# A change to a kernel

A Trainium2 kernel in raw Bass. Each change is traced through the code before it is run; then its result is given, and at the end why.

## The inputs

From the reference program:

~~~python
kernel_name = 'mk_conv_preact_d1_conv_nchw192_ee3bb5'
~~~

The reference program's inputs, by name, type and shape:

~~~text
x: float32 [8, 192, 128, 128]
L0_conv_Wi: float32 [64, 192]
L0_conv_bi: float32 [64]
L0_conv_W_ih: float32 [192, 64]
L0_conv_W_hh: float32 [192, 64]
L0_conv_b_ih: float32 [192]
L0_conv_b_hh: float32 [192]
L0_conv_Wo: float32 [192, 64]
L0_conv_bo: float32 [192]
~~~

## The kernel

This version passes the check below. Parts that the changes do not touch are left out, as marked.

~~~python
import concourse.bass as bass
from concourse import mybir
from contextlib import ExitStack
def gru_scan_2d_kernel(nc: bass.Bass, x, wi_t, bi, w_ih_t, w_hh_t, b_ih, b_hh, wo_t, bo,
                       avg_part, sel_low, sel_high_a, sel_high_b, out):
    fp32 = mybir.dt.float32
    ALU = mybir.AluOpType
    ACT = mybir.ActivationFunctionType
    B, C, HH, WW = x.shape
    D = wi_t.shape[1]
    P = 128
    EPS = 1e-5
    PX = HH * WW
    PAIRS = B // 2
    T = WW
    N2 = 2 * HH
    HALF = WW // 2
    TILE = 512
    ROWS = TILE // WW
    TILES = PX // TILE
    XW = 3 * TILE
    BW = 16
    NB = WW // BW
    CLOW = P
    CHIGH = C - CLOW
    SPART = C * PX // P
    CHUNK = 768
    CPI = SPART // CHUNK
    CHUNKS = 2 * CPI
    BNF = CHUNK // 2
    NSTAT = 2 * CPI
    PRO = SPART // XW
    N_WEIGHT_LOADS = 6 + 2 * (5 + 3 * 4)
    WSLOTS = 9
    PSLOTS = 4
    SXS = 6
    XPS = 3
    XFS = 3
    TSLOTS = 10
    assert 2 * CHUNKS == T and CHIGH == D == 64 and HH == WW == P
    x_px = x.rearrange("b c h w -> b c (h w)")
    out_px = out.rearrange("b c h w -> b c (h w)")
    x_flat = x.rearrange("b c h w -> b (c h w)").rearrange("b (p m) -> b p m", p=P)
    seq_next = nc.dram_tensor("seq_next", [P, NB, HH, BW], fp32).ap()
    hsum_last = [nc.dram_tensor(f"hsum_last{i}", [P, NB, HH, BW], fp32).ap() for i in range(2)]
    SIDE_BY_SIDE = T // 2
    S_GROUPS, S_MEANS, S_CHANNELS, S_DEVIATION, S_WEIGHTS, S_BIAS = (64, 65), 66, 67, 68, 69, 70
    PROJECT_FROM = 71
    project_at = {PROJECT_FROM + 7 * m // 4: m for m in range(TILES)}
    project_tile = [j if k == 0 else TILES - 1 - j for j in reversed(range(TILES // 2)) for k in range(2)]
    UNITS = 3 * TILES
    finish_tile_of = [j if k == 0 else TILES - 1 - j for j in range(TILES // 2) for k in range(2)]
    unit_at = {}
    for t in range(3, T):
        u = len(unit_at)
        if t < SIDE_BY_SIDE:
            free = t % 8 > 0
        else:
            free = t > S_BIAS and (t not in project_at or u % 3 != 1)
        if u < UNITS and free:
            unit_at[t] = u
    assert len(unit_at) == UNITS and max(project_at) + 2 < T
    unit_step = {u: t for t, u in unit_at.items()}
    N_ACT = sum(1 for t in unit_at if t < SIDE_BY_SIDE)
    N_DVE = UNITS - N_ACT
# ... lines 66 to 70 left out
    SQUARES = (64, 32, 16, 0)
# ... lines 72 to 74 left out
    def square_pieces(k):
        p = SQUARES[k]
        q = SQUARES[k - 1] if k else HH
        pieces = [(slice(p // BW, q // BW), slice(p, HH))]
        if k:
            pieces.append((slice(q // BW, NB), slice(p, q)))
        return pieces
    PIECES = sum(len(square_pieces(k)) for k in range(4))
    clear_at = {}
    for k, at in ((0, 101), (1, 117), (2, 124)):
        for blocks, rows in square_pieces(k):
            step = 2 if blocks.stop - blocks.start > 1 and (rows.stop - rows.start) <= 32 else 1
            for b in range(blocks.start, blocks.stop, step):
                clear_at[at] = (k, slice(b, min(b + step, blocks.stop)), rows)
                at += 1
    clear_after = [(slice(0, 1), slice(0, HH)), (slice(1, NB), slice(0, 16))]
    CLEARS = len(clear_at) + len(clear_after)
    ctx = ExitStack()
    with ctx:
        def sb(name, shape, dt=fp32):
            return ctx.enter_context(nc.sbuf_tensor(name, shape, dt))
        def sem(name):
            return ctx.enter_context(nc.semaphore(name))
        seq = sb("seq", [P, NB, HH, BW])
        hsum = sb("hsum", [P, NB, HH, BW])
        work = sb("work", [P, WSLOTS * XW])
        y = sb("y", [P, 2, TILE])
        bn = sb("bn", [P, 2, NSTAT * 6])
        h = sb("h", [P, 2, 2, N2])
        r = sb("r", [P, 2, N2])
        z = sb("z", [P, 2, N2])
        v = sb("v", [P, 2, N2])
        wi_low = sb("wi_low", [P, D])
        wi_high = sb("wi_high", [P, P])
        wa = sb("wa", [P, D])
        wb = sb("wb", [P, D])
        wc = sb("wc", [P, P])
        wh = sb("wh", [P, 3, D])
        wx = sb("wx", [P, 3, D])
        wo_a = sb("wo_a", [P, P])
        wo_b = sb("wo_b", [P, P])
        wo_c = sb("wo_c", [P, P])
        s_avg = sb("s_avg", [P, P])
        s_low = sb("s_low", [P, P])
# ... lines 119 to 131 left out
        xp = work[:, 0:XPS * XW].rearrange("p (s k n) -> p s k n", s=XPS, k=3)
        xf = work[:, XPS * XW:(XPS + XFS) * XW].rearrange("p (s k n) -> p s k n", s=XFS, k=3)
        at = (XPS + XFS) * XW
        hs = work[:, at:at + 4 * TILE].rearrange("p (s b r w) -> p s b r w", s=2, b=NB, r=2 * ROWS)
# ... lines 136 to 139 left out
        bank = [ctx.enter_context(nc.psum_tensor(f"bank{i}", [P, TILE], fp32)) for i in range(8)]
# ... lines 141 to 145 left out
        next_ps = bank[6]
        unit_ps = bank[7]
        stat_ps = bank[6]
        w_loaded = sem("w_loaded")
        w_zeroed = sem("w_zeroed")
# ... lines 151 to 158 left out
        xp_loaded = [sem(f"xp_loaded{i}") for i in range(XPS)]
        xp_used = sem("xp_used")
        high_ready = sem("high_ready")
        staged = sem("staged")
        stage_stored = [sem(f"stage_stored{i}") for i in range(2)]
        seq_fetched = sem("seq_fetched")
        hsum_dumped = [sem(f"hsum_dumped{i}") for i in range(4)]
        hsum_cleared = sem("hsum_cleared")
        hs_loaded = [sem(f"hs_loaded{i}") for i in range(2)]
        xf_loaded = [sem(f"xf_loaded{i}") for i in range(XFS)]
        xf_stored = [sem(f"xf_stored{i}") for i in range(XFS)]
        unit_ready = sem("unit_ready")
        unit_biased = sem("unit_biased")
        unit_added = sem("unit_added")
        unit_finished = sem("unit_finished")
        xe_loaded = [sem(f"xe_loaded{i}") for i in range(TSLOTS)]
        xe_stored = [sem(f"xe_stored{i}") for i in range(TSLOTS)]
        fin_ready = sem("fin_ready")
        x_finished = sem("x_finished")
        stat_dve = sem("stat_dve")
        stat_pe = sem("stat_pe")
        stat_sd = sem("stat_sd")
        x_rn_ready = [sem(f"x_rn_ready{c}") for c in range(2)]
        x_z_ready = [sem(f"x_z_ready{c}") for c in range(2)]
        pre_r = [sem(f"pre_r{c}") for c in range(2)]
# ... lines 184 to 194 left out
        NSD = 17
        NSP = 3
        def state_before(g, t):
            return (T + 1) * g + t + 1
        def units_by_act(g, u):
            return N_ACT * (g - 1) + min(u, N_ACT)
        def units_by_dve(g, u):
            return N_DVE * (g - 1) + max(u - N_ACT, 0)
        def pair_of(view, c, t):
            j = t if t < HALF else T - 1 - t
            there_first = t < HALF
            if c == 0:
                block, k = 2 * j // BW, 2 * j % BW
                if there_first:
                    return view[:, block, :, k:k + 2]
                return view[:, block, :, k + 1:k - 1 if k else None:-1]
            if there_first:
                rows = view[:, :, 2 * j:2 * j + 2, :]
            else:
                rows = view[:, :, 2 * j + 1:2 * j - 1 if j else None:-1, :]
            return rows.rearrange("p b r w -> p r b w")
        def as_pair(buf, c):
            return buf.rearrange("p (s d) -> p s d", d=2) if c == 0 else buf.rearrange("p (d b w) -> p d b w", d=2, b=NB)
        def rows_of(i):
            first = ROWS * i
            if first < HALF:
                return slice(2 * first, 2 * (first + ROWS) - 1, 2)
            top = 2 * (T - 1 - first) + 1
            low = top - 2 * ROWS
            return slice(top, low if low >= 0 else None, -2)
        def rows_among_eight(i):
            return slice(0, 2 * ROWS - 1, 2) if ROWS * i < HALF else slice(2 * ROWS - 1, None, -2)
        def eight_rows(q):
            return slice(2 * ROWS * q, 2 * ROWS * (q + 1))
        def columns(rows, side):
            v = rows.rearrange("p b r (w s) -> p r b w s", s=2)
            return v[:, :, :, :, 0] if side == 0 else v[:, :, ::-1, ::-1, 1]
        def natural(ps, side):
            return ps.rearrange("p (r s b w) -> p r s b w", r=ROWS, s=2, b=NB)[:, :, side]
        def blocked(ps, side):
            return ps.rearrange("p (b r w s) -> p r b w s", b=NB, r=ROWS, s=2)[:, :, :, :, side]
        def half(tile, side):
            rows = tile.rearrange("p (r w) -> p r w", r=ROWS)
            rows = rows[:, :, 0:HALF] if side == 0 else rows[:, :, WW - 1:HALF - 1:-1]
            return rows.rearrange("p r (b w) -> p r b w", b=NB)
        LOW = slice(0, D)
        HIGH = slice(D, P)
        OUT_PARTS = ((0, 0, LOW, slice(0, D)), (0, 1, HIGH, slice(D, CLOW)), (1, 1, LOW, slice(0, D)),
# ... lines 243 to 245 left out
        def _(sp):
            def load_x(tile, pair, i, loaded):
                px = slice(i * TILE, (i + 1) * TILE)
                images = slice(2 * pair, 2 * pair + 2)
                sp.dma_start(tile[:, 0:2, :], x_px[images, 0:CLOW, px].rearrange("b c n -> c b n")).then_inc(loaded, 16)
                for k in range(2):
                    sp.dma_start(tile[k * D:(k + 1) * D, 2, :], x_px[2 * pair + k, CLOW:C, px]).then_inc(loaded, 16)
            def load_chunk(pair, n):
                k = CHUNKS * (pair - 1) + n
                if n >= SXS:
                    sp.wait_ge(sx_used, k - SXS + 1)
                elif pair == 1:
                    sp.wait_ge(x0_used, 3 * WSLOTS + XPS)
                else:
                    sp.wait_ge(xp_used, TILES * (pair - 1))
                src = x_flat[2 * pair + n % 2, :, n // 2 * CHUNK:(n // 2 + 1) * CHUNK]
                sp.dma_start(sx[:, k % SXS, :], src).then_inc(sx_loaded[k % SXS], 16)
            def load_next_x(pair, m):
                k = TILES * (pair - 1) + m
                if m < XPS:
                    sp.wait_ge(sx_used, CHUNKS * pair)
                else:
                    sp.wait_ge(xp_used, k - XPS + 1)
                load_x(xp[:, k % XPS], pair, project_tile[m], xp_loaded[k % XPS])
            def store_seq(pair, q):
                k = TILES // 2 * (pair - 1) + q
                sp.wait_ge(staged, 2 * (k + 1))
                rows = eight_rows(TILES // 2 - 1 - q)
                sp.dma_start(seq_next[:, :, rows, :], stage[:, k % 2]).then_inc(stage_stored[k % 2], 16)
            def fetch_seq(g, k):
                for c in range(2):
                    sp.wait_ge(x_z_ready[c], T * g + grown_at[k] + 1)
                stored = TILES // 2 * g + TILES // 2 - SQUARES[k] // (2 * ROWS)
                for a in range(2):
                    sp.wait_ge(stage_stored[a], 16 * ((stored + 1 - a) // 2))
                for blocks, rows in square_pieces(k):
                    sp.dma_start(seq[:, blocks, rows, :], seq_next[:, blocks, rows, :]).then_inc(seq_fetched, 16)
            def dump_hsum(g, k):
                for c in range(2):
                    sp.wait_ge(h_added[c], T * g + grown_at[k] + 1)
                for blocks, rows in square_pieces(k):
                    sp.dma_start(hsum_last[g % 2][:, blocks, rows, :], hsum[:, blocks, rows, :])\
                      .then_inc(hsum_dumped[k], 16)
            def load_hsum(g, q):
                k = TILES // 2 * (g - 1) + q
                if q == 0:
                    for a in range(4):
                        sp.wait_ge(hsum_dumped[a], 16 * len(square_pieces(a)) * g)
                if k >= 2:
                    sp.wait_ge(unit_ready, 6 * (k - 1))
                sp.dma_start(hs[:, k % 2], hsum_last[(g - 1) % 2][:, :, eight_rows(q), :]).then_inc(hs_loaded[k % 2], 16)
            def load_x_again(g, n):
                k = TILES * (g - 1) + n
                if k >= XFS:
                    sp.wait_ge(xf_stored[k % XFS], 96 * (k // XFS))
                i = finish_tile_of[n]
                px = slice(i * TILE, (i + 1) * TILE)
                for unit, a, lanes, channels in OUT_PARTS:
                    sp.dma_start(xf[lanes, k % XFS, unit, :], x_px[2 * (g - 1) + a, channels, px])\
                      .then_inc(xf_loaded[k % XFS], 16)
            def store_out(g, n):
                k = TILES * (g - 1) + n
                s = k % XFS
                sp.wait_ge(unit_added, units_by_act(g, 3 * (n + 1)))
                if units_by_dve(g, 3 * (n + 1)):
                    sp.wait_ge(unit_finished, units_by_dve(g, 3 * (n + 1)))
                i = finish_tile_of[n]
                px = slice(i * TILE, (i + 1) * TILE)
                for unit, a, lanes, channels in OUT_PARTS:
                    sp.dma_start(out_px[2 * (g - 1) + a, channels, px], xf[lanes, s, unit, :])\
                      .then_inc(xf_stored[s], 16)
            for j in range(PRO // 2):
# ... lines 318 to 330 left out
            for g in range(PAIRS):
                last, more = g > 0, g + 1 < PAIRS
                if more:
                    for n in range(4):
                        load_chunk(g + 1, n)
                if last:
                    dump_hsum(g - 1, 3)
                for t in range(-2, T):
                    if last and t in hsum_back_at:
                        load_hsum(g, hsum_back_at[t])
                    if last and t in out_at:
                        store_out(g, out_at[t])
                    if last and t in x_back_at:
                        load_x_again(g, x_back_at[t])
                    if more and 0 <= t < CHUNKS - 4:
                        load_chunk(g + 1, t + 4)
                    if more and t in x_next_at:
                        load_next_x(g + 1, x_next_at[t])
                    if more and t in seq_out_at:
                        store_seq(g + 1, seq_out_at[t])
                    if more and t in dump_at:
                        dump_hsum(g, dump_at[t])
                    if more and t in fetch_at:
                        fetch_seq(g, fetch_at[t])
                if more:
                    fetch_seq(g, 3)
            for i in range(TILES):
                s = i % TSLOTS
                if i < TSLOTS:
                    for c in range(2):
                        sp.wait_ge(x_z_ready[c], T * PAIRS)
                else:
                    sp.wait_ge(xe_stored[s], 48 * (i // TSLOTS))
                load_x(xe[:, s], PAIRS - 1, i, xe_loaded[s])
            for s in range(XFS):
                stored = TILES * (PAIRS - 1)
                sp.wait_ge(xf_stored[s], 96 * ((stored + XFS - 1 - s) // XFS))
        @block.gpsimd
        def _(pool):
            for weight in (wi_high, wo_a, wo_b):
                pool.memset(weight[:], 0.0)
            pool.memset(wo_c[:], 0.0).then_inc(w_zeroed, 1)
            for b in range(NB):
                pool.memset(hsum[:, b], 0.0).then_inc(hsum_cleared, 1)
            def clear(blocks, rows):
                pool.memset(hsum[:, blocks, rows, :], 0.0).then_inc(hsum_cleared, 1)
            def make_v(g, t, c):
                pool.wait_ge(z_ready[c], T * g + t + 1)
                pool.tensor_tensor(v[:, c, :], z[:, c, :], h[:, c, (t + 1) % 2, :], ALU.mult).then_inc(v_ready[c], 1)
            def add_h(g, t, c):
                pool.wait_ge(h_ready[c], state_before(g, t + 1))
                if T * g + t + c > 0:
                    pool.wait_ge(h_added[1 - c], T * g + t + c)
                px = pair_of(hsum, c, t)
                pool.tensor_tensor(px, px, as_pair(h[:, c, t % 2, :], c), ALU.add).then_inc(h_added[c], 1)
            def add_x(g, u):
                k = TILES * (g - 1) + u // 3
                biased = units_by_act(g, u) + 1
                pool.wait_ge(unit_biased, biased)
                pool.wait_ge(xf_loaded[k % XFS], 96 * (k // XFS + 1))
                to = xf[:, k % XFS, u % 3, :]
                pool.tensor_tensor(to, to, y[:, (biased - 1) % 2, :], ALU.add).then_inc(unit_added, 1)
            for g in range(PAIRS):
                if g > 0:
                    pool.wait_ge(hsum_dumped[3], 16 * len(square_pieces(3)) * g)
                    for blocks, rows in clear_after:
                        clear(blocks, rows)
                pool.wait_ge(hsum_cleared, NB + CLEARS * g)
                for t in range(T):
                    make_v(g, t, 0)
                    make_v(g, t, 1)
                    add_h(g, t, 0)
                    add_h(g, t, 1)
                    if g > 0 and t in unit_at and unit_at[t] < N_ACT:
                        add_x(g, unit_at[t])
                    if g + 1 < PAIRS and t in clear_at:
                        k, blocks, rows = clear_at[t]
                        pool.wait_ge(hsum_dumped[k], 16 * len(square_pieces(k)) * (g + 1))
                        clear(blocks, rows)
        @block.scalar
        def _(act):
            act.wait_ge(w_zeroed, 1)
            def load(dst, src):
                act.dma_start(dst, src).then_inc(w_loaded, 16)
            bo_col = bo.rearrange("(c o) -> c o", o=1)
            bi_col = bi.rearrange("(c o) -> c o", o=1)
            b_ih_col = b_ih.rearrange("(c o) -> c o", o=1)
# ... lines 418 to 424 left out
            for k in range(2):
                half = slice(k * D, (k + 1) * D)
                other = slice((1 - k) * D, (2 - k) * D)
                load(wi_high[half, other], wi_t[CLOW:C, :])
                load(wo_c[half, half], wo_t[:, CLOW:C])
                load((wo_a, wo_b)[k][half, :], wo_t[:, 0:CLOW])
                load(bi2[half, :], bi_col)
                load(bo_high[half, :], bo_col[CLOW:C, :])
                for gate in range(3):
                    of = slice(gate * D, (gate + 1) * D)
                    load(wx[half, gate, :], w_ih_t[:, of])
                    load(wh[half, gate, :], w_hh_t[:, of])
                    load(bih[half, gate:gate + 1], b_ih_col[of, :])
                    load(bhh[half, gate:gate + 1], b_hh_col[of, :])
            def deviation(g):
                act.wait_ge(stat_dve, NSD * g + 6)
                act.activation(sm[:, 1, :], sm[:, 0, :], ACT.Sqrt).then_inc(stat_sd, 1)
                act.preload_act_table(ACT.Sigmoid)
            def project_first():
                act.wait_ge(stat_dve, NSD)
                for i in range(TILES):
                    act.wait_ge(x0_used, i + 1)
                    ps = proj_ps[i % 2][:, :].rearrange("p (b r w) -> p b r w", b=NB, r=ROWS)
                    act.activation(seq[:, :, rows_of(i), :], ps, ACT.Identity, bias=bseq[:, 0:1])\
                       .then_inc(seq_written, 1)
            def project_next(pair, m):
                k = TILES * (pair - 1) + m
                s = k // 2 % 2
                act.wait_ge(xp_used, k + 1)
                if m % 2 == 0 and k >= 4:
                    act.wait_ge(stage_stored[s], 16 * (k // 4))
                ps = next_ps[:, :].rearrange("p (b r w) -> p b r w", b=NB, r=ROWS)
                act.activation(stage[:, s, :, rows_among_eight(project_tile[m]), :], ps, ACT.Identity,
                               bias=bseq[:, 0:1]).then_inc(staged, 1)
            def add_bias(g, u):
                k = units_by_act(g, u)
                act.wait_ge(unit_ready, UNITS * (g - 1) + u + 1)
                if k >= 2:
                    act.wait_ge(unit_added, k - 1)
                bias = bo_high if u % 3 == 2 else bo_low
                act.activation(y[:, k % 2, :], unit_ps[:, :], ACT.Identity, bias=bias[:, 0:1])\
                   .then_inc(unit_biased, 1)
            def gate_r(g, t, c):
                act.wait_ge(pre_r[c], T * g + t + 1)
                act.activation(r[:, c, :], rx_ps[c][:, 0:N2], ACT.Sigmoid, bias=brz[:, 0:1]).then_inc(r_ready[c], 1)
            def gate_z(g, t, c):
                act.wait_ge(pre_z[c], T * g + t + 1)
                act.activation(z[:, c, :], z_ps[c][:, 0:N2], ACT.Sigmoid, bias=brz[:, 1:2]).then_inc(z_ready[c], 1)
            def gate_n(g, t, c):
                act.wait_ge(t2_ready[c], T * g + t + 1)
                act.activation(hn_ps[c][:, 0:N2], r[:, c, :], ACT.Tanh, bias=bih[:, 2:3]).then_inc(n_ready[c], 1)
            def scan(g):
                for t in range(T):
                    gate_r(g, t, 0)
                    gate_z(g, t, 0)
                    gate_r(g, t, 1)
                    gate_n(g, t, 0)
                    gate_z(g, t, 1)
                    gate_n(g, t, 1)
                    if g > 0 and t in unit_at and unit_at[t] < N_ACT:
                        add_bias(g, unit_at[t])
                    if g + 1 < PAIRS and t == S_DEVIATION:
                        deviation(g + 1)
                    if g + 1 < PAIRS and t in project_at:
                        project_next(g + 1, project_at[t])
            def store_last(i):
                s = i % TSLOTS
                act.wait_ge(x_finished, i + 1)
                px = slice(i * TILE, (i + 1) * TILE)
                images = slice(2 * (PAIRS - 1), 2 * PAIRS)
                act.dma_start(out_px[images, 0:CLOW, px].rearrange("b c n -> c b n"), xe[:, s, 0:2, :])\
                   .then_inc(xe_stored[s], 16)
                for k in range(2):
                    act.dma_start(out_px[2 * (PAIRS - 1) + k, CLOW:C, px], xe[k * D:(k + 1) * D, s, 2, :])\
                       .then_inc(xe_stored[s], 16)
# ... lines 500 to 505 left out
            for s in range(TSLOTS):
                act.wait_ge(xe_stored[s], 48 * ((TILES + TSLOTS - 1 - s) // TSLOTS))
        @block.tensor
        def _(pe):
            pe.wait_ge(w_loaded, 16 * N_WEIGHT_LOADS)
            def group_means(g):
                pe.wait_ge(stat_dve, NSD * g + 2)
                pe.matmul(stat_ps[:, 0:2], s_avg[:, :], mv[:, :, 0], start=True, stop=True).then_inc(stat_pe, 1)
            def channel_stats(g):
                pe.wait_ge(stat_dve, NSD * g + 5)
                pe.matmul(stat_ps[:, 8:10], s_low[:, :], mv[:, 0, :], start=True, stop=True)
                pe.matmul(stat_ps[:, 10:12], s_low[:, :], mv[:, 1, :], start=True, stop=True)
                pe.matmul(stat_ps[:, 12:14], s_ha[:, :], mv[:, 0, :], start=True, stop=False)
                pe.matmul(stat_ps[:, 12:14], s_hb[:, :], mv[:, 1, :], start=False, stop=True).then_inc(stat_pe, 1)
            def mean_bias(g):
                pe.wait_ge(stat_dve, NSD * g + 13)
                pe.matmul(stat_ps[:, 16:17], wi_high[:, :], sm[:, 8, 2:3], start=True, stop=False,
                          skip_group_check=True)
                pe.matmul(stat_ps[HIGH, 16:17], wi_low[:, :], sm[:, 8, 0:1], start=False, stop=True,
                          skip_group_check=True)
                pe.matmul(stat_ps[LOW, 16:17], wi_low[:, :], sm[:, 8, 1:2], start=False, stop=True,
                          skip_group_check=True).then_inc(stat_pe, 1)
            def project_first():
                pe.wait_ge(stat_dve, NSD)
                for i in range(TILES):
# ... lines 531 to 538 left out
                    for side in range(2):
                        pe.matmul(blocked(ps, side)[HIGH], wa[:, :], half(x0[:, s, 0, :], side), start=False, stop=True,
                                  skip_group_check=True)
                        last = pe.matmul(blocked(ps, side)[LOW], wb[:, :], half(x0[:, s, 1, :], side), start=False,
                                         stop=True, skip_group_check=True)
                    last.then_inc(x0_used, 1)
            def project_high(pair, m, side):
                k = TILES * (pair - 1) + m
                tile = xp[:, k % XPS, 2, :]
                if side == 0:
                    pe.wait_ge(stat_dve, NSD * (pair + 1))
                    pe.wait_ge(xp_loaded[k % XPS], 48 * (k // XPS + 1))
                    if k > 0:
                        pe.wait_ge(staged, k)
                pe.matmul(blocked(next_ps[HIGH], side), wc[LOW, HIGH], half(tile[LOW], side), start=side == 0,
                          stop=False, skip_group_check=True)
                last = pe.matmul(blocked(next_ps[LOW], side), wc[HIGH, LOW], half(tile[HIGH], side), start=side == 0,
                                 stop=False, skip_group_check=True)
                if side == 1:
                    last.then_inc(high_ready, 1)
            def project_low(pair, m):
                k = TILES * (pair - 1) + m
                pe.wait_ge(high_ready, k + 1)
                for side in range(2):
                    pe.matmul(blocked(next_ps[HIGH], side), wa[:, :], half(xp[:, k % XPS, 0, :], side), start=False,
                              stop=True, skip_group_check=True)
                    last = pe.matmul(blocked(next_ps[LOW], side), wb[:, :], half(xp[:, k % XPS, 1, :], side),
                                     start=False, stop=True, skip_group_check=True)
                last.then_inc(xp_used, 1)
            def unit_begins(g, u):
                k = TILES // 2 * (g - 1) + u // 6
                pe.wait_ge(hs_loaded[k % 2], 16 * (k // 2 + 1))
                if units_by_act(g, u):
                    pe.wait_ge(unit_biased, units_by_act(g, u))
                if units_by_dve(g, u):
                    pe.wait_ge(unit_finished, units_by_dve(g, u))
            def sums(g, u, side):
                k = TILES // 2 * (g - 1) + u // 6
                return columns(hs[:, k % 2, :, rows_among_eight(finish_tile_of[u // 3]), :], side)
            def unit_half(g, u, side):
                if side == 0:
                    unit_begins(g, u)
                px = sums(g, u, side)
                if u % 3 == 1:
                    pe.matmul(natural(unit_ps[HIGH], side), wo_a[LOW, HIGH], px[LOW], start=side == 0, stop=True,
                              skip_group_check=True)
                    last = pe.matmul(natural(unit_ps[LOW], side), wo_b[HIGH, LOW], px[HIGH], start=side == 0,
                                     stop=True, skip_group_check=True)
                else:
                    wo = (wo_a, wo_b) if u % 3 == 0 else (wo_c, wo_c)
                    pe.matmul(natural(unit_ps[LOW], side), wo[0][LOW, LOW], px[LOW], start=side == 0, stop=True,
                              skip_group_check=True)
                    last = pe.matmul(natural(unit_ps[HIGH], side), wo[1][HIGH, HIGH], px[HIGH], start=side == 0,
                                     stop=True, skip_group_check=True)
                if side == 1:
                    last.then_inc(unit_ready, 1)
            def x_part(ps, gate, c, t, start):
                px = pair_of(seq, c, t)
                pe.matmul(as_pair(ps[LOW, :], c), wx[HIGH, gate, :], px[HIGH], start=start, stop=False,
                          skip_group_check=True)
                return pe.matmul(as_pair(ps[HIGH, :], c), wx[LOW, gate, :], px[LOW], start=start, stop=False,
                                 skip_group_check=True)
            def x_z(g, t, c):
                if T * g + t > 0:
                    pe.wait_ge(z_ready[c], T * g + t)
                x_part(z_ps[c][:, 0:N2], 1, c, t, True).then_inc(x_z_ready[c], 1)
            def x_r(g, t, c):
                if T * g + t > 0:
                    pe.wait_ge(t2_ready[c], T * g + t)
                x_part(rx_ps[c][:, 0:N2], 0, c, t, True)
            def x_n(g, t, c):
                x_part(rx_ps[c][:, N2:2 * N2], 2, c, t, False).then_inc(x_rn_ready[c], 1)
            def h_part(ps, gate, t, c, start):
                state = h[:, c, (t + 1) % 2, :]
                pe.matmul(ps[LOW, 0:N2], wh[LOW, gate, :], state[LOW], start=start, stop=True, skip_group_check=True)
                return pe.matmul(ps[HIGH, 0:N2], wh[HIGH, gate, :], state[HIGH], start=start, stop=True,
                                 skip_group_check=True)
            def h_r(g, t, c):
                pe.wait_ge(x_rn_ready[c], T * g + t + 1)
                pe.wait_ge(h_ready[c], state_before(g, t))
                h_part(rx_ps[c], 0, t, c, False).then_inc(pre_r[c], 1)
            def h_n(g, t, c):
                h_part(hn_ps[c], 2, t, c, True).then_inc(pre_n[c], 1)
            def h_z(g, t, c):
                pe.wait_ge(x_z_ready[c], T * g + t + 1)
                h_part(z_ps[c], 1, t, c, False).then_inc(pre_z[c], 1)
            def scan(g):
                if g == 0:
                    pe.wait_ge(seq_written, TILES)
                else:
                    pe.wait_ge(seq_fetched, 16 * PIECES * g)
                x_r(g, 0, 0)
                x_n(g, 0, 0)
                x_z(g, 0, 0)
                for t in range(T):
                    u = unit_at[t] if g > 0 and t in unit_at else None
                    m = project_at[t] if g + 1 < PAIRS and t in project_at else None
                    crossed = u is not None and u % 3 == 1
                    straight = u is not None and u % 3 != 1
                    h_r(g, t, 0)
                    x_r(g, t, 1)
                    h_n(g, t, 0)
                    x_n(g, t, 1)
                    h_z(g, t, 0)
                    x_z(g, t, 1)
                    h_r(g, t, 1)
                    if m is not None:
                        project_high(g + 1, m, 0)
                    if crossed:
                        unit_half(g, u, 0)
                    h_n(g, t, 1)
                    if m is not None:
                        project_high(g + 1, m, 1)
                    if crossed:
                        unit_half(g, u, 1)
                    if t + 1 < T:
                        x_r(g, t + 1, 0)
                    h_z(g, t, 1)
                    if t + 1 < T:
                        x_n(g, t + 1, 0)
                    if straight:
                        unit_half(g, u, 0)
                    if t + 1 < T:
                        x_z(g, t + 1, 0)
                    if straight:
                        unit_half(g, u, 1)
                    if m is not None:
                        project_low(g + 1, m)
                    if g + 1 < PAIRS:
                        if t == S_MEANS:
                            group_means(g + 1)
                        if t == S_CHANNELS:
                            channel_stats(g + 1)
                        if t == S_BIAS:
                            mean_bias(g + 1)
            def finish_last():
                for c in range(2):
                    pe.wait_ge(h_added[c], T * PAIRS)
                for i in range(TILES):
                    s = i % 2
                    if i >= 2:
                        pe.wait_ge(x_finished, i - 1)
                    for k, wo in enumerate((wo_a, wo_b, wo_c)):
                        for side in range(2):
                            last = pe.matmul(natural(fin_ps[s][k][:, :], side), wo[:, :],
                                             columns(hsum[:, :, rows_of(i), :], side), start=side == 0, stop=True,
                                             skip_group_check=True)
                    last.then_inc(fin_ready, 1)
            group_means(0)
            channel_stats(0)
# ... lines 689 to 695 left out
        def _(dve):
            def weights_prepared():
                dve.wait_ge(w_loaded, 16 * N_WEIGHT_LOADS)
                dve.tensor_tensor(brz[:, 0:2], bih[:, 0:2], bhh[:, 0:2], ALU.add).then_inc(w_ready, 1)
                dve.tensor_scalar(wo_a[:, :], wo_a[:, :], 0.25, None, ALU.mult).then_inc(w_ready, 1)
                dve.tensor_scalar(wo_b[:, :], wo_b[:, :], 0.25, None, ALU.mult).then_inc(w_ready, 1)
                dve.tensor_scalar(wo_c[:, :], wo_c[:, :], 0.25, None, ALU.mult).then_inc(w_ready, 1)
            def half_chunk_stats(pair, n, k):
                c = CHUNKS * (pair - 1) + n
                if k == 0:
                    dve.wait_ge(sx_loaded[c % SXS], 16 * (c // SXS + 1))
                to = 12 * (n // 2) + 6 * k
                ins = dve.bn_stats(bn[:, n % 2, to:to + 6], sx[:, c % SXS, k * BNF:(k + 1) * BNF])
                if k == 1:
                    ins.then_inc(sx_used, 1)
            def make_t1(g, t, c):
                k = T * g + t
                dve.wait_ge(r_ready[c], k + 1)
                dve.wait_ge(pre_n[c], k + 1)
                dve.scalar_tensor_tensor(out=r[:, c, :], in0=hn_ps[c][:, 0:N2], scalar=bhh[:, 2:3], in1=r[:, c, :],
                                         op0=ALU.add, op1=ALU.mult).then_inc(t1_ready[c], 1)
            def make_t2(g, t, c):
                dve.wait_ge(t1_ready[c], T * g + t + 1)
                dve.tensor_tensor(r[:, c, :], rx_ps[c][:, N2:2 * N2], r[:, c, :], ALU.add).then_inc(t2_ready[c], 1)
            def make_u(g, t, c):
                dve.wait_ge(n_ready[c], T * g + t + 1)
                dve.wait_ge(z_ready[c], T * g + t + 1)
                dve.scalar_tensor_tensor(out=hn_ps[c][:, N2:2 * N2], in0=z[:, c, :], scalar=1.0, in1=hn_ps[c][:, 0:N2],
                                         op0=ALU.subtract, op1=ALU.mult).then_inc(u_ready[c], 1)
            def make_h(g, t, c):
                k = T * g + t
                dve.wait_ge(u_ready[c], k + 1)
                dve.wait_ge(v_ready[c], k + 1)
                if k >= 2:
                    dve.wait_ge(h_added[c], k - 1)
                dve.tensor_tensor(h[:, c, t % 2, :], v[:, c, :], hn_ps[c][:, N2:2 * N2], ALU.subtract)\
                   .then_inc(h_ready[c], 1)
            def add_x(g, u):
                k = TILES * (g - 1) + u // 3
                of = u % 3
                dve.wait_ge(unit_ready, UNITS * (g - 1) + u + 1)
                dve.wait_ge(xf_loaded[k % XFS], 96 * (k // XFS + 1))
                to = xf[:, k % XFS, of, :]
                dve.scalar_tensor_tensor(out=to, in0=unit_ps[:, :], scalar=(bo_high if of == 2 else bo_low)[:, 0:1],
                                         in1=to, op0=ALU.add, op1=ALU.add).then_inc(unit_finished, 1)
            def scan(g):
                for c in range(2):
                    if g > 0:
                        dve.wait_ge(h_added[c], T * g)
                    dve.memset(h[:, c, 1, :], 0.0).then_inc(h_ready[c], 1)
                for t in range(T):
                    stats = g + 1 < PAIRS and t < CHUNKS
                    make_t1(g, t, 0)
                    make_t2(g, t, 0)
                    make_t1(g, t, 1)
                    make_u(g, t, 0)
                    make_t2(g, t, 1)
                    make_h(g, t, 0)
                    if stats:
                        half_chunk_stats(g + 1, t, 0)
                    make_u(g, t, 1)
                    make_h(g, t, 1)
                    if stats:
                        half_chunk_stats(g + 1, t, 1)
                    if g > 0 and t in unit_at and unit_at[t] >= N_ACT:
                        add_x(g, unit_at[t])
                    if g + 1 < PAIRS:
                        if t in S_GROUPS:
                            stats_of_groups(g + 1, S_GROUPS.index(t))
                        if t == S_MEANS:
                            mean_squares(g + 1)
                        if t == S_CHANNELS:
                            channel_variance(g + 1)
                        if t == S_WEIGHTS:
                            scaled_weights(g + 1)
                        if t == S_BIAS:
                            seq_bias(g + 1)
            def stat_done(g, k):
                dve.wait_ge(stat_dve, NSD * g + k)
            def stats_of_groups(g, a):
                if g > 0:
                    dve.wait_ge(sx_used, CHUNKS * g)
                dve.bn_aggr(mv[:, a, :], bn[:, a, :]).then_inc(stat_dve, 1)
            def mean_squares(g):
                stat_done(g, 2)
                dve.wait_ge(stat_pe, NSP * g + 1)
                dve.tensor_tensor(sm[:, 2, 0:2], mv[:, :, 0], stat_ps[:, 0:2], ALU.subtract).then_inc(stat_dve, 1)
                stat_done(g, 3)
                dve.tensor_tensor(sm[:, 3, 0:2], sm[:, 2, 0:2], sm[:, 2, 0:2], ALU.mult).then_inc(stat_dve, 1)
                stat_done(g, 4)
                dve.tensor_tensor(mv[:, :, 1], mv[:, :, 1], sm[:, 3, 0:2], ALU.add).then_inc(stat_dve, 1)
            def channel_variance(g):
                dve.wait_ge(stat_pe, NSP * g + 2)
                chan = stat_ps[:, 8:14].rearrange("p (i k) -> p i k", k=2)
                dve.tensor_scalar(sm[:, 0, :], chan[:, :, 1], EPS, None, ALU.add).then_inc(stat_dve, 1)
                dve.tensor_copy(sm[:, 4, :], chan[:, :, 0]).then_inc(stat_dve, 1)
            def scaled_weights(g):
# ... lines 793 to 798 left out
                stat_done(g, 10)
                dve.tensor_scalar(sm[:, 10, :], sm[:, 7, :], -0.5, 1.5, ALU.mult, ALU.add).then_inc(stat_dve, 1)
                stat_done(g, 11)
                dve.tensor_tensor(sm[:, 11, :], sm[:, 5, :], sm[:, 10, :], ALU.mult).then_inc(stat_dve, 1)
                stat_done(g, 12)
                dve.scalar_tensor_tensor(out=sm[:, 8, :], in0=sm[:, 4, :], scalar=-1.0, in1=sm[:, 11, :],
                                         op0=ALU.mult, op1=ALU.mult).then_inc(stat_dve, 1)
                dve.tensor_scalar(wa[:, :], wi_low[:, :], sm[:, 11, 0:1], None, ALU.mult).then_inc(stat_dve, 1)
                dve.tensor_scalar(wb[:, :], wi_low[:, :], sm[:, 11, 1:2], None, ALU.mult).then_inc(stat_dve, 1)
                dve.tensor_scalar(wc[:, :], wi_high[:, :], sm[:, 11, 2:3], None, ALU.mult).then_inc(stat_dve, 1)
            def seq_bias(g):
                dve.wait_ge(stat_pe, NSP * g + 3)
                dve.tensor_tensor(bseq[:, :], stat_ps[:, 16:17], bi2[:, :], ALU.add).then_inc(stat_dve, 1)
            def finish_last():
                for i in range(TILES):
                    s = i % TSLOTS
                    dve.wait_ge(fin_ready, i + 1)
                    dve.wait_ge(xe_loaded[s], 48 * (i // TSLOTS + 1))
                    for k in range(3):
                        ins = dve.scalar_tensor_tensor(
                            out=xe[:, s, k, :], in0=fin_ps[i % 2][k][:, :],
                            scalar=(bo_low if k < 2 else bo_high)[:, 0:1], in1=xe[:, s, k, :],
                            op0=ALU.add, op1=ALU.add)
                    ins.then_inc(x_finished, 1)
# ... lines 823 to 843 left out
def kernel(x, L0_conv_Wi, L0_conv_bi, L0_conv_W_ih, L0_conv_W_hh, L0_conv_b_ih, L0_conv_b_hh, L0_conv_Wo, L0_conv_bo):
# ... lines 845 to 872 left out
    args = [nc.dram_tensor(name, a.shape, mybir.dt.from_np(a.dtype), kind="ExternalInput").ap()
            for name, a in arrays.items()]
    out = nc.dram_tensor("out", arrays["x"].shape, mybir.dt.float32, kind="ExternalOutput").ap()
# ... lines 876 to 878 left out
~~~

## The check

Each version is built for the chip and then run in the instruction-level simulator with its race detector on. The run must end, and the outputs must be finite and agree with the reference within bounds. A version can fail by a data race, a semaphore race, a deadlock, NaN or inf, wrong values, a read of memory that it has not written, or a refusal by the build. The simulator fills memory that was never written with NaN and refuses most reads of bytes that still belong to an earlier tile. The race detector takes semaphore waits and drains, with what follows from them, as order. Queue order serves between TensorE's matmuls and transposes, except in the row-tile case below; on another engine it does not order a compute instruction's write after an earlier compute instruction's read, whatever the distance. It also counts as data races, when nothing orders them, two engines on one PSUM bank and 32-partition quadrant, reads included; two matmuls from different row tiles of one tiling mode into one bank and quadrant; and two Pool instructions in which different Q7 cores both read or both write the same 16 partitions, the cores being counted from each operand's start partition. A wait on an engine's compute instruction covers its earlier compute instructions. Most reads of SBUF or PSUM bytes last written under another tensor's name are refused, padding included.

## Change 1, to the kernel above

~~~diff
--- before.py
+++ after.py
@@ -42,6 +42,7 @@
     out_px = out.rearrange("b c h w -> b c (h w)")
     x_flat = x.rearrange("b c h w -> b (c h w)").rearrange("b (p m) -> b p m", p=P)
     seq_next = nc.dram_tensor("seq_next", [P, NB, HH, BW], fp32).ap()
+    ident_dram = nc.dram_tensor("ident_dram", [D, D], fp32).ap()
     hsum_last = [nc.dram_tensor(f"hsum_last{i}", [P, NB, HH, BW], fp32).ap() for i in range(2)]
     SIDE_BY_SIDE = T // 2
     S_GROUPS, S_MEANS, S_CHANNELS, S_DEVIATION, S_WEIGHTS, S_BIAS = (64, 65), 66, 67, 68, 69, 70
@@ -98,7 +99,7 @@
         seq = sb("seq", [P, NB, HH, BW])
         hsum = sb("hsum", [P, NB, HH, BW])
         work = sb("work", [P, WSLOTS * XW])
-        y = sb("y", [P, 2, TILE])
+        ident = sb("ident", [P, D])
         bn = sb("bn", [P, 2, NSTAT * 6])
         h = sb("h", [P, 2, 2, N2])
         r = sb("r", [P, 2, N2])
@@ -168,7 +169,10 @@
         xf_loaded = [sem(f"xf_loaded{i}") for i in range(XFS)]
         xf_stored = [sem(f"xf_stored{i}") for i in range(XFS)]
         unit_ready = sem("unit_ready")
-        unit_biased = sem("unit_biased")
+        unit_begun = sem("unit_begun")
+        ident_zeroed = sem("ident_zeroed")
+        ident_written = sem("ident_written")
+        ident_loaded = sem("ident_loaded")
         unit_added = sem("unit_added")
         unit_finished = sem("unit_finished")
         xe_loaded = [sem(f"xe_loaded{i}") for i in range(TSLOTS)]
@@ -301,6 +305,8 @@
                 i = finish_tile_of[n]
                 px = slice(i * TILE, (i + 1) * TILE)
                 for unit, a, lanes, channels in OUT_PARTS:
+                    if 3 * n + unit < N_ACT and unit != 1:
+                        lanes = HIGH if lanes == LOW else LOW
                     sp.dma_start(xf[lanes, k % XFS, unit, :], x_px[2 * (g - 1) + a, channels, px])\
                       .then_inc(xf_loaded[k % XFS], 16)
             def store_out(g, n):
@@ -370,6 +376,8 @@
             for weight in (wi_high, wo_a, wo_b):
                 pool.memset(weight[:], 0.0)
             pool.memset(wo_c[:], 0.0).then_inc(w_zeroed, 1)
+            pool.memset(ident[0:D, :], 0.0)
+            pool.memset(ident[D:P, :], 1.0).then_inc(ident_zeroed, 1)
             for b in range(NB):
                 pool.memset(hsum[:, b], 0.0).then_inc(hsum_cleared, 1)
             def clear(blocks, rows):
@@ -383,13 +391,6 @@
                     pool.wait_ge(h_added[1 - c], T * g + t + c)
                 px = pair_of(hsum, c, t)
                 pool.tensor_tensor(px, px, as_pair(h[:, c, t % 2, :], c), ALU.add).then_inc(h_added[c], 1)
-            def add_x(g, u):
-                k = TILES * (g - 1) + u // 3
-                biased = units_by_act(g, u) + 1
-                pool.wait_ge(unit_biased, biased)
-                pool.wait_ge(xf_loaded[k % XFS], 96 * (k // XFS + 1))
-                to = xf[:, k % XFS, u % 3, :]
-                pool.tensor_tensor(to, to, y[:, (biased - 1) % 2, :], ALU.add).then_inc(unit_added, 1)
             for g in range(PAIRS):
                 if g > 0:
                     pool.wait_ge(hsum_dumped[3], 16 * len(square_pieces(3)) * g)
@@ -401,8 +402,6 @@
                     make_v(g, t, 1)
                     add_h(g, t, 0)
                     add_h(g, t, 1)
-                    if g > 0 and t in unit_at and unit_at[t] < N_ACT:
-                        add_x(g, unit_at[t])
                     if g + 1 < PAIRS and t in clear_at:
                         k, blocks, rows = clear_at[t]
                         pool.wait_ge(hsum_dumped[k], 16 * len(square_pieces(k)) * (g + 1))
@@ -436,6 +435,14 @@
                     load(wh[half, gate, :], w_hh_t[:, of])
                     load(bih[half, gate:gate + 1], b_ih_col[of, :])
                     load(bhh[half, gate:gate + 1], b_hh_col[of, :])
+            act.wait_ge(ident_zeroed, 1)
+            act.dma_start(ident_dram, ident[LOW, :]).then_inc(ident_written, 16)
+            act.wait_ge(ident_written, 16)
+            diagonal = ident_dram.rearrange("a b -> (a b)")[0:D * D:D + 1].rearrange("(a o) -> a o", o=1)
+            act.dma_start(diagonal, ident[HIGH, 0:1], allow_slow_non_contiguous=True).then_inc(ident_written, 16)
+            act.wait_ge(ident_written, 32)
+            for lanes in (LOW, HIGH):
+                act.dma_start(ident[lanes, :], ident_dram).then_inc(ident_loaded, 16)
             def deviation(g):
                 act.wait_ge(stat_dve, NSD * g + 6)
                 act.activation(sm[:, 1, :], sm[:, 0, :], ACT.Sqrt).then_inc(stat_sd, 1)
@@ -457,13 +464,11 @@
                 act.activation(stage[:, s, :, rows_among_eight(project_tile[m]), :], ps, ACT.Identity,
                                bias=bseq[:, 0:1]).then_inc(staged, 1)
             def add_bias(g, u):
-                k = units_by_act(g, u)
+                k = TILES * (g - 1) + u // 3
                 act.wait_ge(unit_ready, UNITS * (g - 1) + u + 1)
-                if k >= 2:
-                    act.wait_ge(unit_added, k - 1)
                 bias = bo_high if u % 3 == 2 else bo_low
-                act.activation(y[:, k % 2, :], unit_ps[:, :], ACT.Identity, bias=bias[:, 0:1])\
-                   .then_inc(unit_biased, 1)
+                act.activation(xf[:, k % XFS, u % 3, :], unit_ps[:, :], ACT.Identity, bias=bias[:, 0:1])\
+                   .then_inc(unit_added, 1)
             def gate_r(g, t, c):
                 act.wait_ge(pre_r[c], T * g + t + 1)
                 act.activation(r[:, c, :], rx_ps[c][:, 0:N2], ACT.Sigmoid, bias=brz[:, 0:1]).then_inc(r_ready[c], 1)
@@ -569,29 +574,54 @@
                 k = TILES // 2 * (g - 1) + u // 6
                 pe.wait_ge(hs_loaded[k % 2], 16 * (k // 2 + 1))
                 if units_by_act(g, u):
-                    pe.wait_ge(unit_biased, units_by_act(g, u))
+                    pe.wait_ge(unit_added, units_by_act(g, u))
                 if units_by_dve(g, u):
                     pe.wait_ge(unit_finished, units_by_dve(g, u))
             def sums(g, u, side):
                 k = TILES // 2 * (g - 1) + u // 6
                 return columns(hs[:, k % 2, :, rows_among_eight(finish_tile_of[u // 3]), :], side)
-            def unit_half(g, u, side):
+            def crossed_half(g, u, side):
                 if side == 0:
                     unit_begins(g, u)
-                px = sums(g, u, side)
                 if u % 3 == 1:
-                    pe.matmul(natural(unit_ps[HIGH], side), wo_a[LOW, HIGH], px[LOW], start=side == 0, stop=True,
+                    px = sums(g, u, side)
+                    pe.matmul(natural(unit_ps[HIGH], side), wo_a[LOW, HIGH], px[LOW], start=side == 0,
+                              stop=u >= N_ACT, skip_group_check=True)
+                    last = pe.matmul(natural(unit_ps[LOW], side), wo_b[HIGH, LOW], px[HIGH], start=side == 0,
+                                     stop=u >= N_ACT, skip_group_check=True)
+                else:
+                    px = unit_x(g, u, side)
+                    pe.matmul(natural(unit_ps[HIGH], side), ident[LOW, :], px[LOW], start=side == 0, stop=False,
                               skip_group_check=True)
-                    last = pe.matmul(natural(unit_ps[LOW], side), wo_b[HIGH, LOW], px[HIGH], start=side == 0,
-                                     stop=True, skip_group_check=True)
+                    last = pe.matmul(natural(unit_ps[LOW], side), ident[HIGH, :], px[HIGH], start=side == 0,
+                                     stop=False, skip_group_check=True)
+                if side == 1:
+                    last.then_inc(unit_ready if u >= N_ACT else unit_begun, 1)
+            def straight_half(g, u, side):
+                first = u >= N_ACT
+                if side == 0:
+                    if first:
+                        unit_begins(g, u)
+                    else:
+                        pe.wait_ge(unit_begun, units_by_act(g, u) + 1)
+                if u % 3 == 1:
+                    px = unit_x(g, u, side)
+                    weights = (ident, ident)
+                    columns_of = (slice(0, D), slice(0, D))
                 else:
-                    wo = (wo_a, wo_b) if u % 3 == 0 else (wo_c, wo_c)
-                    pe.matmul(natural(unit_ps[LOW], side), wo[0][LOW, LOW], px[LOW], start=side == 0, stop=True,
-                              skip_group_check=True)
-                    last = pe.matmul(natural(unit_ps[HIGH], side), wo[1][HIGH, HIGH], px[HIGH], start=side == 0,
-                                     stop=True, skip_group_check=True)
+                    px = sums(g, u, side)
+                    weights = (wo_a, wo_b) if u % 3 == 0 else (wo_c, wo_c)
+                    columns_of = (LOW, HIGH)
+                pe.matmul(natural(unit_ps[LOW], side), weights[0][LOW, columns_of[0]], px[LOW],
+                          start=first and side == 0, stop=True, skip_group_check=True)
+                last = pe.matmul(natural(unit_ps[HIGH], side), weights[1][HIGH, columns_of[1]], px[HIGH],
+                                 start=first and side == 0, stop=True, skip_group_check=True)
                 if side == 1:
                     last.then_inc(unit_ready, 1)
+            def unit_x(g, u, side):
+                k = TILES * (g - 1) + u // 3
+                pe.wait_ge(xf_loaded[k % XFS], 96 * (k // XFS + 1))
+                return natural(xf[:, k % XFS, u % 3, :], side)
             def x_part(ps, gate, c, t, start):
                 px = pair_of(seq, c, t)
                 pe.matmul(as_pair(ps[LOW, :], c), wx[HIGH, gate, :], px[HIGH], start=start, stop=False,
@@ -625,6 +655,7 @@
             def scan(g):
                 if g == 0:
                     pe.wait_ge(seq_written, TILES)
+                    pe.wait_ge(ident_loaded, 32)
                 else:
                     pe.wait_ge(seq_fetched, 16 * PIECES * g)
                 x_r(g, 0, 0)
@@ -633,8 +664,8 @@
                 for t in range(T):
                     u = unit_at[t] if g > 0 and t in unit_at else None
                     m = project_at[t] if g + 1 < PAIRS and t in project_at else None
-                    crossed = u is not None and u % 3 == 1
-                    straight = u is not None and u % 3 != 1
+                    crossed = u is not None and (u < N_ACT or u % 3 == 1)
+                    straight = u is not None and (u < N_ACT or u % 3 != 1)
                     h_r(g, t, 0)
                     x_r(g, t, 1)
                     h_n(g, t, 0)
@@ -645,23 +676,23 @@
                     if m is not None:
                         project_high(g + 1, m, 0)
                     if crossed:
-                        unit_half(g, u, 0)
+                        crossed_half(g, u, 0)
                     h_n(g, t, 1)
                     if m is not None:
                         project_high(g + 1, m, 1)
                     if crossed:
-                        unit_half(g, u, 1)
+                        crossed_half(g, u, 1)
                     if t + 1 < T:
                         x_r(g, t + 1, 0)
                     h_z(g, t, 1)
                     if t + 1 < T:
                         x_n(g, t + 1, 0)
                     if straight:
-                        unit_half(g, u, 0)
+                        straight_half(g, u, 0)
                     if t + 1 < T:
                         x_z(g, t + 1, 0)
                     if straight:
-                        unit_half(g, u, 1)
+                        straight_half(g, u, 1)
                     if m is not None:
                         project_low(g + 1, m)
                     if g + 1 < PAIRS:
~~~

### Trace

1. Hunks in order.
- Adds DRAM tensor `ident_dram` [64,64].
- SBUF `y` replaced by `ident` [128,64], so space shrinks.
- Semaphore `unit_biased` dropped; `unit_begun`, `ident_zeroed`, `ident_written`, `ident_loaded` added.
- `load_x_again` swaps LOW and HIGH lanes for units 0 and 2 when `3 * n + unit < N_ACT`.
- Pool: two memsets of `ident`.
- Pool `add_x` and its call removed.
- ACT: four DMAs build the identity.
- `add_bias` writes `xf` directly and increments `unit_added`.
- PE: `unit_half` split into `crossed_half` and `straight_half`, plus `unit_x`, all into `unit_ps` (bank 7).
- PE `scan`: waits `ident_loaded`; units below N_ACT run both halves.

2. Numbers. PX = 16384, TILES = 32, UNITS = 96, T = 128. Steps t = 3..63 are 61; removing 8, 16, ..., 56 leaves N_ACT = 54, which is 18 whole tiles. No tile mixes ACT and DVE units.

3. Pool memsets of `ident`. `ident[0:D]` and `ident[D:P]` write disjoint partitions. With cores counted from each start partition, cores 0-3 write both, but on different partitions, so no 16 partitions are written by different cores. The increment sits on the second memset, and the check says a wait on a compute instruction covers the engine's earlier compute instructions. The neighbours write `wo_c` and `hsum`, other tensors.

4. Identity build. DMA 1 copies zeros from `ident[LOW, :]` to `ident_dram` after `ident_zeroed` >= 1. ACT waits `ident_written` >= 16 with one DMA issued. DMA 2 reads the ones in `ident[HIGH, 0:1]` and writes `[0:4096:65]`: 0, 65, ..., 4095, which is 64 elements on the diagonal. Is the wait for 32 ambiguous? DMA 2 is issued only after 16 is reached, so 32 means both have landed. Both reads of `ident` are complete before the reloads overwrite it. The two reloads write disjoint partitions, and PE waits for their total, `ident_loaded` >= 32, before any unit. `ident_dram` is fully written by DMA 1 before it is read. These DMAs do not touch `w_loaded`, so N_WEIGHT_LOADS stands. The keyword `allow_slow_non_contiguous` is builder behaviour; the Trainium skill does not say.

5. Deadlock at start? `ident_zeroed` comes from Pool with no wait in front of it. ACT's `ident_written` waits are only for its own DMAs. PE's wait sits in `scan(0)`, after ACT has issued them. No cycle forms.

6. Values, u = 0 (g = 1, n = 0). The printed OUT_PARTS entries for unit 0 are (0, 0, LOW, 0:64) and (0, 1, HIGH, 64:128). After the swap, image 0 channels 0:64 land in `xf[HIGH]`. `crossed_half` computes `unit_ps[LOW] = ident[HIGH].T @ px[HIGH]`, which puts them back in LOW. `straight_half` adds `wo_a[LOW, LOW]` times `px[LOW]` into LOW as before. ACT writes `xf` in unswapped lanes, and `store_out` uses the unswapped `lanes`. For u = 1 there is no swap: the crossed part is the old one, and the straight part adds `ident[LOW, 0:64]` times x LOW into LOW. The remaining OUT_PARTS entries are left out; the 96 count implies six DMAs. `natural` is applied to both `xf` and `unit_ps`, so columns map one to one. The sum is x + Wo·h + bias, as before. `lanes == LOW` compares slices by value, which is valid.

7. Accumulation bits. Crossed side 0 has `start=True` on HIGH (quadrants 2-3) and LOW (quadrants 0-1). The Trainium skill, "PSUM — Partial Sum Buffer", states that such a matmul clears the bits of the whole bank on the written quadrants. It also states that a strided output sets only its own columns. Side 1 then finds clear bits and overwrites. The straight matmuls have `first` false, find all bits set and add. Between the halves, `x_r`, `h_z` and `x_n` write `rx_ps` and `z_ps`, whose bank assignment is left out. Could `project_high` intervene? It writes bank 6, and `project_at` starts at 71 while ACT units end at t = 63.

8. Row tiles in bank 7. Crossed writes HIGH from rows LOW and LOW from rows HIGH. Straight writes LOW from rows LOW, a different row tile into the same quadrants, which queue order does not cover. `pe.wait_ge(unit_begun, units_by_act(g, u) + 1)` orders it. Counts: g = 1, u = 0 waits 1; u = 53 waits 54; g = 2, u = 0 waits 55. `unit_begun` rises once per u < 54, 54 per pair, on the last crossed matmul, so the counts match. From one unit to the next, `unit_begins` waits `unit_added` >= u. That follows ACT's read, which follows `unit_ready` on the last straight matmul, so the chain orders it.

9. `unit_ready` counts. For u < 54 only the straight half increments it. For u >= 54 with u % 3 == 1 only crossed runs, and it increments `unit_ready`. Otherwise only straight runs, with `first` true, and calls `unit_begins`. This is one increment per unit, so `UNITS * (g - 1) + u + 1` and `6 * (k - 1)` in `load_hsum` still hold. For u < 54, the `hs` reads in straight for u % 3 != 1 come after `unit_begins` in crossed side 0, which waits `hs_loaded`.

10. ACT's write to `xf`. Prior accesses are the DMA load and the PE read. PE waits `xf_loaded[k % 3]` >= 96·(k//3+1) in `unit_x`: crossed for u % 3 != 1, straight for u % 3 == 1. Both precede the `unit_ready` increment, which ACT waits on. For k = 0 the value is 96; for k = 17, slot 2, it is 576; for g = 2, k = 32, slot 2, it is 1056, matching 11 loads. Each ACT write touches only its own unit's third of the slot.

11. Removed waits. Pool's `unit_biased` and `xf_loaded` waits are gone, as is ACT's `unit_added >= k - 1`, which guarded only `y`. `unit_added` now has the single incrementer ACT, once per ACT unit. `store_out` waits `units_by_act(g, 3(n+1))`, which covers the writes. The reload of a slot waits `xf_stored`. PE's wait on bank 7 now uses `unit_added`, which sits on the same ACT read as `unit_biased` did. At u = 54 it waits 54·g, and at u = 0 of g = 2 it waits 54 and `unit_finished` 42.

12. New cycle through SP? PE now blocks at step t on `xf_loaded`. The schedule tables `x_back_at`, `out_at` and `hsum_back_at` are left out. Before the change, Pool blocked on the same load after `add_h(g, t)`, and PE could run at most to `h_r(t+2)`, since `make_h(t+1)` needs `make_v(t+1)`. Now PE blocks before `h_n(t, 1)`. A cycle needs SP, ahead of that load, to wait on work of step t. `store_out` and `load_hsum` wait on earlier units. `load_chunk(g+1, t'+4)` waits `sx_used` >= chunk t'-2 of this pair, so a load placed at t' <= t needs only finished steps. For u = 0 at t = 3 the loop from t = -2 gives room.

13. Weighing. No race, count mismatch or unwritten read follows from the printed lines. The riskiest new access is the straight matmul into bank 7 from the other row tile, closed by `pe.wait_ge(unit_begun, units_by_act(g, u) + 1)`. Next is ACT's overwrite of `xf`, closed by the `unit_ready` wait. Residual risk lies in the build's handling of the diagonal DMA and in the omitted schedule. The forecast is a pass.

Verdict before the run: it passes the check (chance of passing: 77 in 100).

### Result

The version failed with a data race.

~~~text
RaceCondition: Serialization hazard (Pool instruction with Q7 core 4 writing SBUF partitions 64-79 then Pool instruction with Q7 core 0 writing SBUF partitions 64-79): the earlier instruction is Pool instruction #8 and engine Pool is only synchronized with Pool instructions through #4 when the current instruction issues; two Q7 cores both reading, or both writing, the same 16 SBUF partitions at the same time can corrupt data and hang the Pool engine (seen on trn2 hardware). Make the Pool engine wait for the earlier instruction's completion before it issues the current one.
Earlier instruction:
I-2884 :  PL Memset out=[dt.float32@wo_c_set:[[128, 128], [1, 128]]] mode=Const constant=0  update:S[w_zeroed]++1
Current instruction:
I-2886 :  PL Memset out=[dt.float32@ident_set+4096:[[64, 64], [1, 64]]] mode=Const constant=1065353216  update:S[ident_zeroed]++1
~~~

## Trying a fix

The message pairs I-2884, the `wo_c` memset over 128 partitions, with I-2886, `pool.memset(ident[D:P, :], 1.0)`. Cores are counted from each operand's start: in I-2884 core 4 writes 64-79, while I-2886 starts at partition 64, so its core 0 writes 64-79. Step 3 compared only the two `ident` memsets and dismissed the neighbours as other tensors, but the hazard goes by partitions. The change set it off by adding an offset memset with no wait before it. A repair must order every earlier full-height memset before it; `w_zeroed` >= 1 does, since that wait also covers `wi_high`, `wo_a` and `wo_b`. The same slip lies behind it: `hsum[:, b]` again has core 4 on 64-79, so Pool must wait for `ident_zeroed` too.

~~~diff
--- before.py
+++ after.py
@@ -378,5 +378,7 @@
             pool.memset(wo_c[:], 0.0).then_inc(w_zeroed, 1)
             pool.memset(ident[0:D, :], 0.0)
+            pool.wait_ge(w_zeroed, 1)
             pool.memset(ident[D:P, :], 1.0).then_inc(ident_zeroed, 1)
+            pool.wait_ge(ident_zeroed, 1)
             for b in range(NB):
                 pool.memset(hsum[:, b], 0.0).then_inc(hsum_cleared, 1)
~~~

Both waits name increments already issued by Pool with nothing blocking them, so no deadlock or new count arises, and the offset memset is ordered on both sides. `ident[0:D]` stays unordered with `ident[D:P]`, but their partitions differ. The later printed Pool operands span all partitions. The remaining risk is a second fault hidden by this early stop: the schedule around `xf_loaded`, the diagonal DMA, or the row tiles in bank 7. The printed counts support them, so a pass is likely. Chance of passing: 80 in 100.

The patched version passed the check.

The patch cures the fault: Pool now waits on both sides of the offset memset, and the check passed; it was not run on a chip. The wait for `ident_zeroed` was not tested alone. The patch gives up the cores' overlap across two memset boundaries, nothing else of the change. "A repair must order every earlier full-height memset before it" is too strong: filling the ones through an operand that starts at partition 0 needs no order. No other printed Pool operand needs mending.

## Why change 1 failed

The deciding rule comes from the check: Q7 cores are counted from each Pool operand's start partition, and different cores may not write the same 16 partitions unordered, whatever the tensors. Before the change every printed Pool operand started at partition 0, so each core kept its own partitions. The Trainium skill, "GPSIMD Engine Reference", agrees that consecutive Pool instructions are no barrier between cores.

On a chip, the message reports, the hazard can corrupt data and hang the Pool engine, as seen on trn2.

The trace in hindsight. Step 3 went wrong by assuming that the rule needs shared bytes: "The neighbours write `wo_c` and `hsum`, other tensors." Mapping cores to partitions for those neighbours as well, the one before and the one after, would have shown both conflicts.

Step 13's "No race, count mismatch or unwritten read follows from the printed lines" is therefore false, and its ranking of risks omitted this access. Step 12's "Now PE blocks before `h_n(t, 1)`" holds only for u % 3 != 1; otherwise the `xf_loaded` wait falls later, in `straight_half`. The counts in steps 2, 8, 10 and 11 recount correctly. The trace named no second fault, and the patched version showed none in the check.

To carry over. When a change adds a Pool instruction whose operand starts at a partition other than 0, map cores to partitions for it and for every Pool instruction before and after it that no drain or wait for the earlier one's completion separates, including those on other tensors. Where different cores would both write, or both read, the same 16 partitions, add a wait, or choose start partitions that give those partitions to the same core.
